# A change to a kernel

A Trainium2 kernel in raw Bass. Each change is traced through the code before it is run; then its result is given, and at the end why.

## The inputs

From the reference program:

~~~python
kernel_name = 'mk_adj_preln_d2_adj_64_abb032'
_drawn_inputs = setup_inputs
def setup_inputs(seed: int = 0):
    np.random.seed(seed)
    _w = jnp.asarray
    def _rec_inputs():
        import jax
        import jax.numpy as jnp
        _gk = jax.random.key(seed)
        x = -0.006082 + 1.001 * jax.random.normal(jax.random.fold_in(_gk, 1), (8192, 64), jnp.float32)
        _a = jax.random.bernoulli(jax.random.fold_in(_gk, 2), 0.000976562, (8192, 8192))
        _a = jnp.logical_or(_a, jnp.swapaxes(_a, -1, -2))
        _a = jnp.logical_or(_a, jnp.eye(8192, dtype=bool))
        adj = _a.astype(jnp.int32)
        return x, adj
    x, adj = _rec_inputs()
    def _L0_gnn_setup():
        import jax, jax.numpy as jnp
        import numpy as np
        ALPHA = 0.2
        NEG_INF = -9000000000000000.0
        key = jax.random.key(seed)
        k1, k2, k3, k4 = jax.random.split(key, 4)
        N, F_IN, F_OUT = (1024, 64, 64)
        h = jax.random.normal(k1, (N, F_IN), dtype=jnp.float32)
        adj = jax.random.randint(k2, (N, N), 0, 2, dtype=jnp.int32)
        lim_W = 1.414 * np.sqrt(6.0 / (F_IN + F_OUT))
        W = jax.random.uniform(k3, (F_IN, F_OUT), minval=-lim_W, maxval=lim_W, dtype=jnp.float32)
        lim_a = 1.414 * np.sqrt(6.0 / (2 * F_OUT + 1))
        a = jax.random.uniform(k4, (2 * F_OUT, 1), minval=-lim_a, maxval=lim_a, dtype=jnp.float32)
        return {'h': h, 'adj': adj, 'W': W, 'a': a}
    _L0_gnn_all = _L0_gnn_setup()
    _L0_gnn_in = {k: v for k, v in _L0_gnn_all.items() if k in ('W', 'a', )}
    del _L0_gnn_all
    def _L1_gnn_setup():
        import jax, jax.numpy as jnp
        import numpy as np
        N = 8192
        F_IN = 64
        F_OUT = 64
        ALPHA = 0.2
        NEG_INF = -9000000000000000.0
        key = jax.random.key(seed)
        k1, k2, k3, k4 = jax.random.split(key, 4)
        h = jax.random.normal(k1, (N, F_IN), dtype=jnp.float32)
        adj = jax.random.randint(k2, (N, N), 0, 2, dtype=jnp.int32)
        W = jax.random.normal(k3, (F_OUT, F_IN), dtype=jnp.float32) * (1.0 / np.sqrt(F_IN))
        a = jax.random.normal(k4, (2 * F_OUT,), dtype=jnp.float32) * (1.0 / np.sqrt(2 * F_OUT))
        return {'h': h, 'adj': adj, 'W': W, 'a': a}
    _L1_gnn_all = _L1_gnn_setup()
    _L1_gnn_in = {k: v for k, v in _L1_gnn_all.items() if k in ('W', 'a', )}
    del _L1_gnn_all
    return {
        "x": x,
        "adj": adj,
        "L0_gnn_W": _L0_gnn_in["W"],
        "L0_gnn_a": _L0_gnn_in["a"],
        "L1_gnn_W": _L1_gnn_in["W"],
        "L1_gnn_a": _L1_gnn_in["a"],
    }
def setup_inputs(seed=0):
    import zlib
    import numpy as np
    out = dict(_drawn_inputs(seed))
    spreads = {}
    factors = {}
    for name, (base, spread) in spreads.items():
        noise = np.random.default_rng([zlib.crc32(name.encode()), seed]).standard_normal(out[name].shape)
        drawn = base * np.exp(spread * noise) if base else spread * noise
        out[name] = jnp.asarray(drawn.astype(out[name].dtype))
    for name, factor in factors.items():
        out[name] = (out[name] * factor).astype(out[name].dtype)
    return out
~~~

## The kernel

This version passes the check below. Parts that the changes do not touch are left out, as marked.

~~~python
from contextlib import ExitStack
import numpy as np
import concourse.bass as bass
from concourse import mybir
ALU = mybir.AluOpType
ACT = mybir.ActivationFunctionType
AX = mybir.AxisListType
F32 = mybir.dt.float32
BF16 = mybir.dt.bfloat16
FP16 = mybir.dt.float16
FP8 = mybir.dt.float8e4
I32 = mybir.dt.int32
U16 = mybir.dt.uint16
U8 = mybir.dt.uint8
P = 128
LEAK = 0.2
EPS = 1e-5
BITS = 16
MARK = 0x40
MARKS = 0x4040
STEEP = 1e20
SPREAD = 12.0
# ... lines 23 to 28 stand in the diff
    GT = 4
    GROUP = GT * P
    GROUPS = N // GROUP
    GTS = (4, 8)
    LGROUPS = tuple(TILES // gt for gt in GTS)
    CTS = (8, 4)
    CHUNKS = tuple(TILES // ct for ct in CTS)
    UTS = (32, 16)
    UNPACKED = 2
    CPU = 4
    BLOCK = CTS[0] * GTS[0] * P
    LAYER = (0, LGROUPS[0] * CHUNKS[0])
    WPT = P // BITS
    LW = 1024
    LT = LW // P
    STEPS = N // LW
    GSTEPS = GT * STEPS
    PACE = GSTEPS // CHUNKS[0]
    AHEAD = 6 * PACE
# ... lines 48 to 50 left out
    H = F + 1
    PARTS = 2
    PIECE = PARTS * H
    COLS = (0, PIECE, 2 * PIECE, 3 * PIECE)
    TOP = 2.0 ** 14
    QT = TILES // 4
# ... lines 57 to 59 left out
    TOG = 4
# ... lines 61 to 65 left out
    FINISH = 6
# ... lines 67 to 71 left out
    def words_at(c, limit):
        done = [s + 1 for s in range(AHEAD + (c - 2) * PACE, AHEAD + (c - 1) * PACE) if (s + 1) % STEPS == 0]
# ... lines 74 to 91 left out
    def chunk(L, g, c):
        return g * CHUNKS[L] + (LAYER[L] + c)
    def where(L, r, e, side):
        if L == 0:
            return r, e
        q = 2 * r + e
        early = q < 3 * OWN_BANKS
        return q // 3 + (6 if early and side else 0), q % 3
    def last_in_bank(L, r, side):
        bank = where(L, r, 1, side)[0]
        return max(k for k in range(GTS[L]) if bank in (where(L, k, 0, side)[0], where(L, k, 1, side)[0]))
    with ExitStack() as ctx:
        def sb(name, shape, dt):
            return ctx.enter_context(nc.sbuf_tensor(name, shape, dt))
        def sem(name):
            return ctx.enter_context(nc.semaphore(name))
        x1 = nc.dram_tensor("x1_scratch", (N, F), F32)
# ... lines 109 to 111 left out
        psum = ctx.enter_context(nc.psum_tensor("psum", [P, 8, 512], F32))
# ... lines 113 to 138 left out
        wrow = sb("wrow", [F, 2, F], F32)
        wcol = sb("wcol", [F, 2, F], F32)
        acol = sb("acol", [F, 2, 2], F32)
        waug = sb("waug", [P, 2, 2, F + 2], F32)
        ones = sb("ones", [P, P], F32)
        mean = sb("mean", [P, TILES], F32)
        var = sb("var", [P, TILES], F32)
        std = sb("std", [P, TILES], F32)
        rstd = sb("rstd", [P, TILES], F32)
        sd = sb("sd", [P, TILES, 2], F32)
# ... lines 149 to 157 stand in the diff
        minus_d = sb("minus_d", [P, TILES], F32)
        bits = [work.rearrange("p (s j i) -> p s j i", s=UNPACKED, j=ut) for ut in UTS]
        tog = [toggle.rearrange("p (s j i) -> p s j i", s=TOG, j=ct) for ct in CTS]
        stage_f = stream.rearrange("p s w -> p (s w)").bitcast(F32)
        big = GTS[1]
# ... lines 163 to 172 left out
        sums_of = (sums0, sums1)
        total_of = (total0, total1)
        x_tiles = (x_tile0, x_tile1)
        y_tiles = (y_tile0, y_tile1)
        hneg_of = (hneg0, hneg1)
        th_of = (th0, th1)
        ex_of = (ex0, ex1)
        tmp_of = (tmp0, tmp1)
        rden_of = (rden0, rden1)
# ... lines 182 to 185 left out
        wh = work_f[:, 0:TILES * F].rearrange("p (t f) -> p t f", t=TILES)
# ... lines 187 to 199 left out
        LC = 8
        vlow = toggle[:, :].bitcast(F32).rearrange("p (c j) -> p c j", j=LW)
        vhigh = work_f[:, TILES * F:2 * TILES * F].rearrange("p (c j) -> p c j", j=LW)
        scores = [vlow[:, c, :] if c < LC // 2 else vhigh[:, c - LC // 2, :] for c in range(LC)]
        nat = natural.rearrange("p s w -> p (s w)").bitcast(U8)
        adj_chunk = nat[:, 0:4 * LW].bitcast(I32)
        masked_d = nat[:, 0:4 * LW].bitcast(F32)
        d_row = nat[:, 4 * LW:8 * LW].bitcast(F32)
        leaked = d_row
# ... lines 209 to 211 left out
        chunk_max = small[:, 2 * P:2 * P + LC]
        chunk_sum = small[:, 2 * P + LC:2 * P + 2 * LC]
        col = [small[:, 3 * P + k:3 * P + k + 1] for k in range(6)]
        s_cur, row_max, row_leak, minus_max, row_sum, row_inv = col
# ... lines 216 to 219 left out
        const_dve = sem("const_dve")
# ... lines 221 to 232 left out
        wh_mm = sem("wh_mm")
        s_turn = sem("s_turn")
        s_copied = sem("s_copied")
# ... lines 236 to 242 stand in the diff
        exp_ready = sem("exp_ready")
        whmean_mm = sem("whmean_mm")
        seed_step = sem("seed_step")
# ... lines 246 to 256 left out
        chunk_used = sem("chunk_used")
# ... lines 258 to 260 left out
        bank_done = sem("bank_done")
        bank_free = sem("bank_free")
        sums_free = sem("sums_free")
        neg_ready = sem("neg_ready")
        tanh_ready = sem("tanh_ready")
        finish_step = sem("finish_step")
# ... lines 267 to 272 stand in the diff
        gen_d_turn = pair("gen_d_turn")
        gen_d_copied = pair("gen_d_copied")
        gen_d_stored = pair("gen_d_stored")
        gen_x_in = pair("gen_x_in")
        gen_in = pair("gen_in")
        gen_masked = pair("gen_masked")
        gen_scores = pair("gen_scores")
        gen_probs = pair("gen_probs")
# ... lines 281 to 283 left out
        gen_neg = pair("gen_neg")
        gen_tanh = pair("gen_tanh")
        gen_y = pair("gen_y")
# ... lines 287 to 292 stand in the diff
            with eng.If(flag_value > 0):
                body()
        def settled(eng):
            eng.sem_inc(apart, 1)
        adj_t = adj.rearrange("(r p) (l w) -> r p l w", p=P, w=LW)
        block = ctx.enter_context(nc.Block())
        src_of = [x, x1[:, :]]
        dst_of = [x1[:, :], out]
        @block.sync
        def _(sp):
            sp.dma_start(wrow[:, 0, :], w0).then_inc(const_in, 16)
            sp.dma_start(wrow[:, 1, :], w1).then_inc(const_in, 16)
# ... lines 305 to 315 left out
            def move(L, g):
                gg = g + L * LGROUPS[0]
                gt = GTS[L]
                src = src_of[L].rearrange("(t p) f -> p t f", p=P)
                dst = dst_of[L].rearrange("(t p) f -> p t f", p=P)
                if not (isinstance(g, int) and gg == 0):
                    sp.wait_ge(finish_step, gg * FINISH)
                settled(sp)
                sp.dma_start(x_tiles[L][:, :, :], src[:, bass.ds(g * gt, gt), :]).then_inc(xt_in, 16)
                sp.wait_ge(y_ready, gg + 1)
                settled(sp)
                sp.dma_start(dst[:, bass.ds(g * gt, gt), :], y_tiles[L][:, :, :]).then_inc(y_stored, 16)
                sp.wait_ge(y_stored, (gg + 1) * 16)
                settled(sp)
            def load_row(L, g):
                gg = g + L * LGROUPS[0]
                rows = GTS[L] * P
# ... lines 333 to 335 left out
                sp.dma_start(into[:, g % 2, :] if isinstance(g, int) else into[:, bass.ds(g % 2, 1), :].rearrange("p o i -> p (o i)"),
                             s_dram[L:L + 1, bass.ds(g * rows, rows)].to_broadcast((P, rows))).then_inc(row_in, 16)
            def general(L):
# ... lines 339 to 341 left out
                with sp.Fori(0, TILES) as r:
                    sp.dma_start(x_gen, src_of[L].rearrange("(t p) f -> t p f", p=P)[bass.ds(r, 1)]
                                 .rearrange("t p f -> (t p) f")).then_inc(gen_x_in[L], 16)
                    for c in range(LC):
                        sp.wait_ge(gen_masked[L], r * LC + (c + 1))
                        settled(sp)
                        sp.dma_start(adj_chunk, adj_t[bass.ds(r, 1), :, c, :].rearrange("r p w -> (r p) w")
                                     ).then_inc(gen_in[L], 16)
                        sp.dma_start(d_row, d_dram[L:L + 1, c * LW:(c + 1) * LW].to_broadcast((P, LW))
                                     ).then_inc(gen_in[L], 16)
# ... lines 352 to 357 left out
            def replace(L, q0, q1, nth):
                rows = slice(q0 * QT * P, q1 * QT * P)
                sp.dma_start(dst_of[L][rows, :], y_general[L][rows, :]).then_inc(gen_fixed[L], 16)
                sp.wait_ge(gen_fixed[L], 16 * nth)
            load_x(0, 0, 4)
            sp.wait_ge(const_dve, 4)
# ... lines 364 to 368 left out
            with sp.Fori(2, GROUPS) as g:
                sp.wait_ge(masks_ready, (g - 1) * CHUNKS[0])
# ... lines 371 to 373 left out
            sp.wait_ge(conv, GROUPS * GSTEPS + STAGES)
# ... lines 375 to 384 left out
            with sp.Fori(2, LGROUPS[1]) as g:
                sp.wait_ge(masks_ready, (g - 1) * CHUNKS[1] + LAYER[1])
                settled(sp)
# ... lines 388 to 394 stand in the diff
            act.sem_inc(stored, 2)
            act.sem_inc(bank_free, GT)
            def store_words(g, k):
                r = g * GT + k
                act.wait_ge(packed, (r + 1) * STEPS + NAT)
                settled(act)
                nc.scalar.copy(words[:, :, bass.ds(r * WPT, WPT)],
                               psum[:, 4 + k % 2, 0:TILES * WPT].rearrange("p (t w) -> p t w", t=TILES)
# ... lines 403 to 409 left out
            def root(L, span):
# ... lines 411 to 413 left out
                nc.scalar.activation(std[:, t], var[:, t], ACT.Sqrt).then_inc(std_ready, 1)
            def rectify(L, b0, b1):
                for b in range(b0, b1):
                    act.wait_ge(turned, L * GROUPS + b + 1)
# ... lines 418 to 421 left out
            def prepare(L):
                act.wait_ge(s_turn, L + 1)
                nc.scalar.copy(s_turned, psum[0:TILES, TURN[L], 0:P]).then_inc(s_copied, 1)
# ... lines 425 to 428 left out
                nc.scalar.activation(uv[:, 1, :], zc[:, 3, :], ACT.Exp).then_inc(exp_ready, 1)
# ... lines 430 to 464 left out
            def signs(L, g, c):
# ... lines 466 to 470 left out
                for j in range(CTS[L] - own_tiles(L, g, c)):
                    t = c * CTS[L] + j
                    ins = nc.scalar.activation(tog[L][:, c % TOG, j, :], row, ACT.Relu,
                                               scale=STEEP, bias=steep_d[:, t:t + 1])
                ins.then_inc(sign_ready, 1)
            def take_sums(L, g, side):
                gt = GTS[L]
                act.wait_ge(sums_free, g + (L * LGROUPS[0] + 1))
                for r in range(gt):
                    last = last_in_bank(L, r, side)
                    if last < gt - 1:
                        act.wait_ge(bank_done, g * (gt - 1) + (L * LGROUPS[0] * (GTS[0] - 1) + last + 1))
                    else:
                        act.wait_ge(chunk_used, chunk(L, g, CHUNKS[L] - 1) + (TOG + 1))
                    settled(act)
                    for e in range(2):
                        bank, third = where(L, r, e, side)
                        ins = nc.scalar.activation(sums_of[L][:, r, PARTS * e:PARTS * (e + 1), :].rearrange("p k h -> p (k h)"),
                                                   psum[:, bank, COLS[third]:COLS[third + 1]], ACT.Copy,
                                                   scale=uv[:, e, bass.ds(g * GTS[L] + r, 1)])
                    ins.then_inc(bank_free, 1)
            def tanh(L, g):
                act.wait_ge(neg_ready, g + (L * LGROUPS[0] + 1))
                settled(act)
                nc.scalar.activation(th_of[L][:, :, :], hneg_of[L][:, :, :], ACT.Tanh, scale=0.5)
                nc.scalar.activation(ex_of[L][:, :, :], hneg_of[L][:, :, :], ACT.Exp).then_inc(tanh_ready, 1)
            def group(L, g, limit, first, side=0):
                act.wait_ge(row_in, (g + (L * LGROUPS[0] + 1)) * 16)
                for c in range(CHUNKS[L]):
# ... lines 500 to 503 left out
                    if not first:
                        if L == 0 and c == 1:
                            take_sums(0, g - 1, 0)
                        if L == 0 and c == 5:
                            tanh(0, g - 1)
                        if L == 1 and c == 2:
                            take_sums(1, g - 1, 1 - side)
                        if L == 1 and c == 13:
                            tanh(1, g - 1)
            act.wait_ge(const_dve, 2)
# ... lines 514 to 519 stand in the diff
            with act.Fori(1, GROUPS - 2) as g:
                group(0, g, ALL, False)
            group(0, GROUPS - 2, GSTEPS, False)
            group(0, GROUPS - 1, 0, False)
            take_sums(0, GROUPS - 1, 0)
            square_of(1, 0)
            square_of(1, 1)
            tanh(0, GROUPS - 1)
# ... lines 528 to 533 left out
            rectify(1, EARLY * QB, GROUPS)
            prepare(1)
            group(1, 0, 0, True)
            with act.Fori(0, LGROUPS[1] // 2 - 1) as h:
# ... lines 538 to 545 stand in the diff
            pool.wait_ge(const_pool, 1)
            nc.gpsimd.affine_select(out=ident[:, :], in_=ident[:, :], compare_op=ALU.not_equal, fill=1.0, base=0,
                                    pattern=[[-1, P]], channel_multiplier=1).then_inc(const_pool, 1)
            def load_adj(row_tile, first_step, steps=range(STEPS)):
                for s in steps:
                    slot = s % STAGES
                    pool.wait_ge(conv, first_step + (s + 1))
                    pool.dma_start(stage[:, slot, :], adj_t[bass.ds(row_tile, 1), :, s, :].rearrange("r p w -> (r p) w")
                                 ).then_inc(stage_in[slot], 16)
            def reduce_tops(L):
                pool.wait_ge(dmax_part, L + 1)
                nc.gpsimd.partition_all_reduce(top[:, :], tops[:, :], P,
                                               bass.bass_isa.ReduceOp.max).then_inc(dmax_ready, 1)
# ... lines 559 to 568 left out
        def _(dve):
            dve.sem_inc(conv, STAGES)
            dve.sem_inc(wh_free, 2)
            dve.sem_inc(parts_ready[0], 2)
            dve.sem_inc(parts_ready[1], 2)
            dve.sem_inc(sums_free, 1)
            links = [0]
            def link(ins):
                links[0] += 1
                ins.then_inc(chain, 1)
                dve.wait_ge(chain, links[0])
            def constants():
# ... lines 581 to 584 left out
                nc.vector.memset(seed_w[:, :], 0.0).then_inc(const_dve, 1)
# ... lines 586 to 592 left out
                link(nc.vector.tensor_reduce(packing_sum, hot.rearrange("p (b w e) -> p w b e", b=8, w=WPT), AX.XY,
                                             ALU.add))
                nc.vector.tensor_copy(pack_w[:, :], packing_sum).then_inc(const_dve, 1)
                dve.wait_ge(const_pe, 1)
                nc.vector.tensor_copy(wcol[:, :, :], psum[0:F, 0, 0:2 * F].rearrange("p (l f) -> p l f", l=2)
                                      ).then_inc(const_dve, 1)
                dve.wait_ge(const_pe, 2)
# ... lines 600 to 605 stand in the diff
                nc.vector.tensor_scalar(natural[:, s % NAT, :], stage[:, s % STAGES, :], 0.0, None,
                                        ALU.is_gt).then_inc(conv, 1)
            def centre(L, q):
                t = slice(q * QT, (q + 1) * QT)
                dve.wait_ge(x_in[q], 16 * (L + 1))
                link(nc.vector.tensor_reduce(mean[:, t], xall[L][:, t, :], AX.X, ALU.add))
                link(nc.vector.tensor_scalar(mean[:, t], mean[:, t], -1.0 / F, None, ALU.mult))
                nc.vector.tensor_tensor(xall[L][:, t, :], xall[L][:, t, :],
                                        mean[:, t].unsqueeze(2).to_broadcast((P, QT, F)),
                                        ALU.add).then_inc(centred, 1)
            def spread_of(L, q):
                t = slice(q * QT, (q + 1) * QT)
                dve.wait_ge(squared, 4 * L + q + 1)
                nc.vector.tensor_reduce(var[:, t], square[L][q], AX.X, ALU.add).then_inc(var_sums, 1)
            def variance(L, span):
# ... lines 621 to 623 left out
                nc.vector.tensor_scalar(var[:, t], var[:, t], 1.0 / F, EPS, ALU.mult, ALU.add).then_inc(var_ready, 1)
# ... lines 625 to 633 left out
            def take_wh(L, i):
                for k in range(QB):
# ... lines 636 to 638 left out
                    dve.wait_ge(wh_mm, b + (L * GROUPS + 1))
                    got = psum[:, PROJ[L] + k % 2, 0:GT * (F + 2)].rearrange("p (t f) -> p t f", t=GT)
                    t = bass.ds(b * GT, GT)
                    nc.vector.tensor_tensor(wh[:, t, :], got[:, :, 0:F],
                                            rstd[:, t].unsqueeze(2).to_broadcast((P, GT, F)), ALU.mult)
# ... lines 644 to 672 stand in the diff
                link(nc.vector.tensor_scalar(zc[:, 1, :], zc[:, 0, :], LEAK, None, ALU.mult))
                link(nc.vector.tensor_tensor(newton[:, :], zc[:, 0, :], zc[:, 1, :], ALU.max))
                nc.vector.tensor_tensor(zc[:, 2, :], zc[:, 0, :], newton[:, :], ALU.subtract)
# ... lines 676 to 678 left out
                nc.vector.tensor_scalar(uv[:, :, :], uv[:, :, :], shift[:, 3:4], None, ALU.mult)
                link(nc.vector.tensor_scalar(dg[:, :, :], dg[:, :, :], shift[:, 2:3], None, ALU.mult))
                dve.sem_inc(factors, 1)
# ... lines 682 to 686 left out
                def split(i):
                    for e in range(2):
                        dve.wait_ge(parts_ready[e], i * 2 + (L * SPLITS + 2))
                    for k in range(2):
                        t = bass.ds((i * 2 + k) * SB, SB)
                        for e in range(2):
                            nc.vector.tensor_tensor(rest[:, e, k, :, :], wh[:, t, :],
                                                    dg[:, e, t].unsqueeze(2).to_broadcast((P, SB, F)),
                                                    ALU.mult).then_inc(scaled[e], 1)
# ... lines 696 to 710 left out
            def plant(L, n):
                if n == 0:
                    dve.wait_ge(whmean_mm, L + 1)
                    nc.vector.tensor_reduce(seed[:, 0:F], psum[:, PROJ[L] + 1, 0:8 * F].rearrange("p (t f) -> p f t", t=8),
                                            AX.X, ALU.add).then_inc(seed_step, 1)
                else:
                    dve.wait_ge(seed_step, L * 8 + n)
                if n == 1:
                    nc.vector.tensor_scalar(seed[:, 0:F], seed[:, 0:F], SEED / N, None, ALU.mult).then_inc(seed_step, 1)
# ... lines 720 to 723 left out
                if n in (5, 7):
                    ins = nc.vector.scalar_tensor_tensor(seed_sum[:, :], seed_part[:, :], ident[:, n // 2 - 1:n // 2],
                                                         seed_sum[:, :], ALU.mult, ALU.add)
# ... lines 727 to 729 left out
                    nc.vector.tensor_tensor(seed[:, :], seed[:, :], seed_part[:, :], ALU.subtract).then_inc(seed_step, 1)
                if n == 8:
                    for k in range(3):
# ... lines 733 to 770 stand in the diff
                    link(nc.vector.tensor_scalar(y_gen, psum[:, 2, 0:F], row_inv, None, ALU.mult))
                    nc.vector.tensor_scalar(hneg0[:, 0, :], y_gen, 0.0, None, ALU.min).then_inc(gen_neg[L], 1)
                    dve.wait_ge(gen_tanh[L], r + 1)
                    link(nc.vector.tensor_scalar(hneg0[:, 0, :], th0[:, 0, :], -0.5, 0.5, ALU.mult, ALU.add))
                    link(nc.vector.reciprocal(hneg0[:, 0, :], hneg0[:, 0, :]))
                    link(nc.vector.tensor_tensor(hneg0[:, 0, :], hneg0[:, 0, :], th0[:, 0, :], ALU.mult))
# ... lines 777 to 780 left out
                    dve.sem_inc(gen_y[L], 1)
                    assert done[0] == GEN_STEPS, done[0]
            def unpack(L, g, u):
                n = chunk(L, g, (u - 1) * CPU)
                if not (isinstance(g, int) and n <= 0):
                    dve.wait_ge(chunk_used, n + TOG)
                gt, ut = GTS[L], UTS[L]
                half = CPU * BLOCK
# ... lines 789 to 798 left out
            def own_signs(L, g, c):
                dve.wait_ge(chunk_used, chunk(L, g, c) + 1)
                dve.wait_ge(row_in, (g + (L * LGROUPS[0] + 1)) * 16)
# ... lines 802 to 808 left out
            def masks(L, g, c, between):
# ... lines 810 to 819 left out
                if c % CPU == 0:
                    dve.wait_ge(unpacked, g * (CHUNKS[L] // CPU) + ((LAYER[L] + c) // CPU + 1))
# ... lines 822 to 828 left out
            def finish(L, g, step):
                gg = g + L * LGROUPS[0]
                gt = GTS[L]
                before = gg * FINISH
                parts4, sum1, inv, h, hn = sums_of[L], total_of[L], rden_of[L], tmp_of[L], hneg_of[L]
                if step == 0:
                    dve.wait_ge(bank_free, g * gt + (L * TILES + gt + GT))
                    nc.vector.tensor_tensor(parts4[:, :, 0:2, :], parts4[:, :, 0:2, :], parts4[:, :, 2:4, :],
                                            ALU.add).then_inc(finish_step, 1)
                if step == 1:
                    dve.wait_ge(finish_step, before + 1)
                    nc.vector.tensor_tensor(sum1[:, :, :], parts4[:, :, 0, :], parts4[:, :, 1, :],
                                            ALU.add).then_inc(finish_step, 1)
                if step == 2:
                    dve.wait_ge(finish_step, before + 2)
                    dve.sem_inc(sums_free, 1)
                    nc.vector.reciprocal(inv[:, :, :], sum1[:, :, F:H]).then_inc(finish_step, 1)
                if step == 3:
                    dve.wait_ge(finish_step, before + 3)
                    nc.vector.tensor_tensor(h[:, :, :], sum1[:, :, 0:F], inv[:, :, :].to_broadcast((P, gt, F)),
                                            ALU.mult).then_inc(finish_step, 1)
                if step == 4:
                    dve.wait_ge(finish_step, before + 4)
                    nc.vector.tensor_scalar(hn[:, :, :], h[:, :, :], 0.0, None, ALU.min).then_inc(neg_ready, 1)
                if step == 5:
                    dve.wait_ge(tanh_ready, gg + 1)
                    nc.vector.scalar_tensor_tensor(hn[:, :, :], ex_of[L][:, :, :], 1.0, th_of[L][:, :, :], ALU.add,
                                                   ALU.mult).then_inc(finish_step, 1)
                if step == 6:
                    dve.wait_ge(xt_in, (gg + 1) * 16)
                    nc.vector.scalar_tensor_tensor(h[:, :, :], h[:, :, :], 0.0, x_tiles[L][:, :, :], ALU.max,
                                                   ALU.add).then_inc(finish_step, 1)
                if step == 7:
                    dve.wait_ge(finish_step, before + FINISH)
# ... lines 863 to 868 stand in the diff
                        finish(0, g, k)
                    if c == 4 and k < 2:
                        finish(0, g, 3 + k)
                    if c == 6 and k > 0:
                        finish(0, g, 4 + k)
                    if c == 7 and k == 0:
                        finish(0, g, 7)
# ... lines 876 to 884 left out
            def group(L, g, limit, first):
                if L == 0:
                    dve.wait_ge(stored, g * GT + (GT + 2))
                for c in range(CHUNKS[L]):
# ... lines 889 to 893 left out
                                convert((g + 1) * (GSTEPS // 8), s)
                        if not first:
                            finish_between(L, g - 1, c, k)
# ... lines 897 to 902 stand in the diff
            spread_of(0, 1)
            centre(0, 3)
            spread_of(0, 2)
# ... lines 906 to 935 left out
            invert_std(1, 1)
            take_wh(1, EARLY)
            prepare(1)
# ... lines 939 to 946 stand in the diff
            pe.sem_inc(chunk_used, TOG)
            def constants():
                pe.wait_ge(const_in, 96)
                pe.wait_ge(const_pool, 2)
                for l in range(2):
                    ins = nc.tensor.transpose(psum[0:F, 0, l * F:(l + 1) * F], wrow[:, l, :], ident[0:F, 0:F])
                ins.then_inc(const_pe, 1)
                pe.wait_ge(const_dve, 3)
# ... lines 955 to 961 stand in the diff
                k = s // STEPS
                pe.wait_ge(conv, step + (STAGES + 1))
                if s % STEPS == 0:
                    pe.wait_ge(stored, g * GT + k + 1)
                settled(pe)
# ... lines 967 to 972 left out
            def prepare(L):
# ... lines 974 to 981 left out
                def project(b):
                    pe.wait_ge(ht_ready, L * GROUPS + b + 1)
                    pe.wait_ge(wh_free, L * GROUPS + b + 1)
# ... lines 985 to 1004 left out
                pe.wait_ge(wh_free, 2 + (L + 1) * GROUPS)
                nc.tensor.transpose(psum[0:TILES, TURN[L], 0:P], sd[:, :, 0], ident[:, :]).then_inc(s_turn, 1)
# ... lines 1007 to 1036 left out
            def seed_bank(L, g, r, side):
                for e in range(2):
                    bank, third = where(L, r, e, side)
                    if third == 0:
                        last = last_in_bank(L, r, side)
# ... lines 1042 to 1050 left out
            def group(L, g, limit, side=0):
                for c in range(CHUNKS[L]):
# ... lines 1053 to 1058 left out
                    for r in range(GTS[L]):
                        if c == 0:
                            seed_bank(L, g, r, side)
                        for j in range(CTS[L]):
                            t = c * CTS[L] + j
                            for e, mask in ((0, tog[L][:, c % TOG, j, r * P:(r + 1) * P]),
                                            (1, bits[L][:, (c // CPU) % UNPACKED, (c % CPU) * CTS[L] + j, r * P:(r + 1) * P])):
                                bank, third = where(L, r, e, side)
# ... lines 1067 to 1094 left out
def kernel(**inputs):
# ... lines 1096 to 1100 left out
    for name in _INS:
        a = np.ascontiguousarray(inputs[name])
        arrays[f"in_{name}_dram"] = a
        args.append(nc.dram_tensor(f"in_{name}_dram", a.shape, _mybir.dt.from_np(a.dtype), kind="ExternalInput").ap())
    args.append(nc.dram_tensor("out_dram", inputs["x"].shape, _mybir.dt.float32, kind="ExternalOutput").ap())
# ... lines 1106 to 1108 left out
~~~

## The check

Each version is built for the chip and then run in the instruction-level simulator with its race detector on. The run must end, and the outputs must be finite and agree with the reference within bounds. A version can fail by a data race, a semaphore race, a deadlock, NaN or inf, wrong values, a read of memory that it has not written, or a refusal by the build. The simulator fills memory that was never written with NaN and refuses most reads of bytes that still belong to an earlier tile.

## Change 1, to the kernel above

~~~diff
--- before.py
+++ after.py
@@ -23,6 +23,7 @@
 TALL = 16.0
 SEED = 2.0 ** -80
 FAR = 1e30
+ABOVE = 1.0001
 def gat2_kernel(nc, x, adj, w0, a0, w1, a1, out):
     N, F = x.shape
     TILES = N // P
@@ -149,9 +150,11 @@
         dg = sb("dg", [P, 2, TILES], F32)
         uv = sb("uv", [P, 2, TILES], F32)
         steep_d = sb("steep_d", [P, TILES], F32)
-        tops = sb("tops", [P, 3], F32)
-        top = sb("top", [P, 3], F32)
-        block_top = sb("block_top", [P, GROUPS], F32)
+        tops = sb("tops", [P, 2], F32)
+        top = sb("top", [P, 2], F32)
+        wsq = sb("wsq", [F, 2, F], F32)
+        wnorm = sb("wnorm", [P, 2], F32)
+        tall = sb("tall", [P, 2], F32)
         beyond = sb("beyond", [P, 2], F32)
         unsafe = sb("unsafe", [P, 2], I32)
         shift = sb("shift", [P, 4], F32)
@@ -236,7 +239,10 @@
         s_stored = sem("s_stored")
         factors = sem("factors")
         wh_free = sem("wh_free")
-        tops_found = sem("tops_found")
+        wsq_ready = sem("wsq_ready")
+        wnorm_mm = sem("wnorm_mm")
+        wnorm_ready = sem("wnorm_ready")
+        tall_ready = sem("tall_ready")
         dmax_part = sem("dmax_part")
         dmax_ready = sem("dmax_ready")
         exp_in = sem("exp_in")
@@ -267,6 +273,12 @@
         y_ready = sem("y_ready")
         xt_in = sem("xt_in")
         y_stored = sem("y_stored")
+        tail_act = sem("tail_act")
+        tail_dve = sem("tail_dve")
+        tail_step = sem("tail_step")
+        tail_neg = sem("tail_neg")
+        tail_tanh = sem("tail_tanh")
+        tail_y = sem("tail_y")
         def pair(name):
             return [sem(f"{name}_{l}") for l in range(2)]
         unsafe_ready = sem("unsafe_ready")
@@ -287,6 +299,14 @@
         gen_y_stored = pair("gen_y_stored")
         gen_fixed = pair("gen_fixed")
         gen_step = pair("gen_step")
+        LAST = LGROUPS[1] - 1
+        TAIL = GTS[1] // 2
+        def tail_row_done(eng, r):
+            last = last_in_bank(1, r, 1)
+            if last < GTS[1] - 1:
+                eng.wait_ge(bank_done, LAST * (GTS[1] - 1) + (LGROUPS[0] * (GTS[0] - 1) + last + 1))
+            else:
+                eng.wait_ge(chunk_used, chunk(1, LAST, CHUNKS[1] - 1) + (TOG + 1))
         def when_unsafe(eng, L, body):
             eng.wait_ge(unsafe_ready, L + 1)
             flag_value = eng.value_load(unsafe[0:1, L:L + 1], min_val=0, max_val=2)
@@ -388,7 +408,15 @@
                 load_row(1, g)
                 move(1, g - 2)
             move(1, LGROUPS[1] - 2)
-            move(1, LGROUPS[1] - 1)
+            sp.wait_ge(finish_step, (LGROUPS[0] + LAST) * FINISH)
+            sp.dma_start(x_tiles[1][:, :, :], src_of[1].rearrange("(t p) f -> p t f", p=P)[:, LAST * GTS[1]:TILES, :]
+                         ).then_inc(xt_in, 16)
+            for h in range(2):
+                t0 = LAST * GTS[1] + h * TAIL
+                sp.wait_ge(tail_y, h + 1)
+                sp.dma_start(dst_of[1].rearrange("(t p) f -> p t f", p=P)[:, t0:t0 + TAIL, :],
+                             y_tiles[1][:, h * TAIL:(h + 1) * TAIL, :]).then_inc(y_stored, 16)
+            sp.wait_ge(y_stored, (LGROUPS[0] + LAST + 2) * 16)
             when_unsafe(sp, 1, lambda: replace(1, 0, 4, 1))
         @block.scalar
         def _(act):
@@ -514,6 +542,8 @@
             for q in range(4):
                 square_of(0, q)
             root(0, 0)
+            act.wait_ge(wnorm_ready, 1)
+            nc.scalar.activation(tall[:, :], wnorm[:, :], ACT.Sqrt, scale=ABOVE * F).then_inc(tall_ready, 1)
             rectify(0, 0, GROUPS)
             prepare(0)
             group(0, 0, ALL, True)
@@ -538,8 +568,18 @@
                 group(1, h * 2 + 1, 0, False, 1)
                 group(1, h * 2 + 2, 0, False, 0)
             group(1, LGROUPS[1] - 1, 0, False, 1)
-            take_sums(1, LGROUPS[1] - 1, 1)
-            tanh(1, LGROUPS[1] - 1)
+            act.wait_ge(sums_free, LAST + (LGROUPS[0] + 1))
+            for r in range(GTS[1]):
+                tail_row_done(act, r)
+                bank, third = where(1, r, 0, 1)
+                nc.scalar.activation(sums_of[1][:, r, 0:PARTS, :].rearrange("p k h -> p (k h)"),
+                                     psum[:, bank, COLS[third]:COLS[third + 1]], ACT.Copy,
+                                     scale=uv[:, 0, LAST * GTS[1] + r:LAST * GTS[1] + r + 1]).then_inc(tail_act, 1)
+            for h in range(2):
+                rows = slice(h * TAIL, (h + 1) * TAIL)
+                act.wait_ge(tail_neg, h + 1)
+                nc.scalar.activation(th_of[1][:, rows, :], hneg_of[1][:, rows, :], ACT.Tanh, scale=0.5)
+                nc.scalar.activation(ex_of[1][:, rows, :], hneg_of[1][:, rows, :], ACT.Exp).then_inc(tail_tanh, 1)
         @block.gpsimd
         def _(pool):
             nc.gpsimd.memset(ident[:, :], 0.0).then_inc(const_pool, 1)
@@ -600,6 +640,8 @@
                 nc.vector.tensor_copy(waug[0:F, :, 0, F:F + 2], psum[0:F, 1, 0:4].rearrange("p (l k) -> p l k", l=2))
                 nc.vector.tensor_copy(waug[0:F, 0, 0, 0:F], wrow[:, 0, :])
                 nc.vector.tensor_copy(waug[0:F, 1, 0, 0:F], wcol[:, 1, :]).then_inc(const_dve, 1)
+                nc.vector.tensor_tensor(wsq[:, 0, :], wrow[:, 0, :], wrow[:, 0, :], ALU.mult)
+                nc.vector.tensor_tensor(wsq[:, 1, :], wcol[:, 1, :], wcol[:, 1, :], ALU.mult).then_inc(wsq_ready, 1)
             def convert(eights, s):
                 dve.wait_ge(stage_in[s % STAGES], (eights + (s // STAGES + 1)) * 16)
                 dve.wait_ge(packed, eights * 8 + (s + 1))
@@ -644,29 +686,25 @@
                     nc.vector.tensor_tensor(sd[:, t, :], got[:, :, F:F + 2],
                                             rstd[:, t].unsqueeze(2).to_broadcast((P, GT, 2)),
                                             ALU.mult).then_inc(wh_free, 1)
-                    dve.wait_ge(wh_free, b + (L * GROUPS + 3))
-                    ins = nc.vector.tensor_reduce(block_top[:, bass.ds(b, 1)], wh[:, t, :], AX.XY, ALU.max,
-                                                  apply_absolute_value=True)
-                ins.then_inc(tops_found, 1)
             def prepare(L):
                 dve.wait_ge(wh_free, 2 + (L + 1) * GROUPS)
-                dve.wait_ge(tops_found, (L + 1) * 4)
                 link(nc.vector.tensor_scalar(minus_d[:, :], sd[:, :, 1], -1.0, None, ALU.mult))
                 nc.vector.tensor_reduce(tops[:, 0:1], sd[:, :, 1], AX.X, ALU.max)
-                nc.vector.tensor_reduce(tops[:, 2:3], minus_d[:, :], AX.X, ALU.max)
-                nc.vector.tensor_reduce(tops[:, 1:2], block_top[:, :], AX.X, ALU.max).then_inc(dmax_part, 1)
+                nc.vector.tensor_reduce(tops[:, 1:2], minus_d[:, :], AX.X, ALU.max).then_inc(dmax_part, 1)
                 if L == 0:
                     for s in range(20, 28):
                         convert(0, s)
                 nc.vector.tensor_scalar(steep_d[:, :], sd[:, :, 1], STEEP, None, ALU.mult)
+                if L == 0:
+                    dve.wait_ge(tall_ready, 1)
                 dve.wait_ge(dmax_ready, L + 1)
                 nc.vector.tensor_scalar(shift[:, 0:1], top[:, 0:1], -1.0, None, ALU.mult)
                 nc.vector.tensor_scalar(shift[:, 1:2], top[:, 0:1], -LEAK, None, ALU.mult)
-                link(nc.vector.tensor_scalar(shift[:, 3:4], top[:, 1:2], 1.0, 1.0 / TOP, ALU.max, ALU.mult))
+                link(nc.vector.tensor_scalar(shift[:, 3:4], tall[:, L:L + 1], 1.0, 1.0 / TOP, ALU.max, ALU.mult))
                 nc.vector.reciprocal(shift[:, 2:3], shift[:, 3:4])
-                link(nc.vector.tensor_tensor(beyond[:, 0:1], top[:, 0:1], top[:, 2:3], ALU.add))
+                link(nc.vector.tensor_tensor(beyond[:, 0:1], top[:, 0:1], top[:, 1:2], ALU.add))
                 nc.vector.tensor_scalar(beyond[:, 0:1], beyond[:, 0:1], SPREAD, None, ALU.is_gt)
-                link(nc.vector.tensor_scalar(beyond[:, 1:2], top[:, 1:2], TALL, None, ALU.is_gt))
+                link(nc.vector.tensor_scalar(beyond[:, 1:2], tall[:, L:L + 1], TALL, None, ALU.is_gt))
                 nc.vector.tensor_tensor(unsafe[:, L:L + 1], beyond[:, 0:1], beyond[:, 1:2], ALU.add
                                         ).then_inc(unsafe_ready, 1)
                 link(nc.vector.tensor_scalar(zc[:, 0, :], sd[:, :, 0], top[:, 0:1], None, ALU.add))
@@ -733,38 +771,50 @@
                         ins = nc.vector.tensor_copy(seed_w[:, COLS[k]:COLS[k] + H], seed_sum[:, :])
                     ins.then_inc(seed_ready, 1)
                     nc.vector.memset(seed[:, F:H], SEED)
-            GEN_STEPS = 5 * LC + 6 + 3 * LC + 3 + 7
+            GEN_STEPS = 5 * LC + 6 + 3 * LC + LC + 2 + 7
+            HALF = LC // 2
             def general(L):
                 dve.sem_inc(gen_masked[L], 1)
                 with dve.Fori(0, TILES) as r:
                     done = [0]
-                    def link(ins):
+                    def link(ins, rolled=0):
                         done[0] += 1
                         ins.then_inc(gen_step[L], 1)
-                        dve.wait_ge(gen_step[L], r * GEN_STEPS + done[0])
-                    for c in range(LC):
-                        dve.wait_ge(gen_in[L], r * (LC * 32) + (c + 1) * 32)
-                        link(nc.vector.tensor_scalar(scores[c], adj_chunk, 0, None, ALU.is_gt))
-                        link(nc.vector.tensor_tensor(masked_d, scores[c], d_row, ALU.mult))
-                        link(nc.vector.tensor_scalar(scores[c], scores[c], FAR, -FAR, ALU.mult, ALU.add))
-                        link(nc.vector.tensor_tensor(scores[c], scores[c], masked_d, ALU.add))
-                        dve.sem_inc(gen_masked[L], 1)
-                        link(nc.vector.tensor_reduce(chunk_max[:, c:c + 1], scores[c], AX.X, ALU.max))
+                        dve.wait_ge(gen_step[L], rolled + (r * GEN_STEPS + done[0]))
+                    def quarter_of(region, c):
+                        return region[:, bass.ds(c, 1), :].rearrange("p o j -> p (o j)")
+                    for half, region in enumerate((vlow, vhigh)):
+                        with dve.Fori(0, HALF) as c:
+                            score = quarter_of(region, c)
+                            dve.wait_ge(gen_in[L], r * (LC * 32) + (c * 32 + (half * HALF + 1) * 32))
+                            link(nc.vector.tensor_scalar(score, adj_chunk, 0, None, ALU.is_gt), c * 5)
+                            link(nc.vector.tensor_tensor(masked_d, score, d_row, ALU.mult), c * 5)
+                            link(nc.vector.tensor_scalar(score, score, FAR, -FAR, ALU.mult, ALU.add), c * 5)
+                            link(nc.vector.tensor_tensor(score, score, masked_d, ALU.add), c * 5)
+                            dve.sem_inc(gen_masked[L], 1)
+                            link(nc.vector.tensor_reduce(chunk_max[:, bass.ds(c + half * HALF, 1)], score, AX.X, ALU.max),
+                                 c * 5)
+                        done[0] += 5 * (HALF - 1)
                     link(nc.vector.tensor_copy(s_cur, sd[:, bass.ds(r, 1), 0]))
                     link(nc.vector.tensor_reduce(row_max, chunk_max, AX.X, ALU.max))
                     link(nc.vector.tensor_tensor(row_max, row_max, s_cur, ALU.add))
                     link(nc.vector.tensor_scalar(row_leak, row_max, LEAK, None, ALU.mult))
                     link(nc.vector.tensor_tensor(row_max, row_max, row_leak, ALU.max))
                     link(nc.vector.tensor_scalar(minus_max, row_max, -1.0, None, ALU.mult))
-                    for c in range(LC):
-                        link(nc.vector.tensor_scalar(scores[c], scores[c], s_cur, None, ALU.add))
-                        link(nc.vector.tensor_scalar(leaked, scores[c], LEAK, None, ALU.mult))
-                        link(nc.vector.tensor_tensor(scores[c], scores[c], leaked, ALU.max))
-                        dve.sem_inc(gen_scores[L], 1)
-                    for c in range(LC):
-                        dve.wait_ge(gen_probs[L], r * LC + (c + 1))
-                        ins = nc.vector.tensor_reduce(chunk_sum[:, c:c + 1], scores[c], AX.X, ALU.add)
-                    link(ins)
+                    for half, region in enumerate((vlow, vhigh)):
+                        with dve.Fori(0, HALF) as c:
+                            score = quarter_of(region, c)
+                            link(nc.vector.tensor_scalar(score, score, s_cur, None, ALU.add), c * 3)
+                            link(nc.vector.tensor_scalar(leaked, score, LEAK, None, ALU.mult), c * 3)
+                            link(nc.vector.tensor_tensor(score, score, leaked, ALU.max), c * 3)
+                            dve.sem_inc(gen_scores[L], 1)
+                        done[0] += 3 * (HALF - 1)
+                    for half, region in enumerate((vlow, vhigh)):
+                        with dve.Fori(0, HALF) as c:
+                            dve.wait_ge(gen_probs[L], r * LC + (c + half * HALF + 1))
+                            link(nc.vector.tensor_reduce(chunk_sum[:, bass.ds(c + half * HALF, 1)], quarter_of(region, c),
+                                                         AX.X, ALU.add), c)
+                        done[0] += HALF - 1
                     link(nc.vector.tensor_reduce(row_sum, chunk_sum, AX.X, ALU.add))
                     link(nc.vector.reciprocal(row_inv, row_sum))
                     dve.wait_ge(gen_mm[L], (r + 1) * LC + 1)
@@ -863,6 +913,51 @@
                     if not (isinstance(g, int) and gg == 0):
                         dve.wait_ge(y_stored, gg * 16)
                     nc.vector.tensor_tensor(y_tiles[L][:, :, :], hn[:, :, :], h[:, :, :], ALU.add).then_inc(y_ready, 1)
+            tail_order = []
+            def tail_rows(h):
+                for r in range(h * TAIL, (h + 1) * TAIL):
+                    tail_row_done(dve, r)
+                    bank, third = where(1, r, 1, 1)
+                    nc.vector.tensor_scalar(sums_of[1][:, r, PARTS:2 * PARTS, :].rearrange("p k h -> p (k h)"),
+                                            psum[:, bank, COLS[third]:COLS[third + 1]],
+                                            uv[:, 1, LAST * GTS[1] + r:LAST * GTS[1] + r + 1], None, ALU.mult
+                                            ).then_inc(tail_dve, 1)
+            def tail(h, step):
+                rows = slice(h * TAIL, (h + 1) * TAIL)
+                parts4, sum1, inv, ht1, hn = (sums_of[1][:, rows], total_of[1][:, rows], rden_of[1][:, rows], tmp_of[1][:, rows],
+                                              hneg_of[1][:, rows])
+                def counts(ins):
+                    tail_order.append((h, step))
+                    ins.then_inc(tail_step, 1)
+                def wait_step(k):
+                    dve.wait_ge(tail_step, tail_order.index((h, k)) + 1)
+                if step == 0:
+                    dve.wait_ge(tail_act, (h + 1) * TAIL)
+                    dve.wait_ge(tail_dve, (h + 1) * TAIL)
+                    counts(nc.vector.tensor_tensor(parts4[:, :, 0:2, :], parts4[:, :, 0:2, :], parts4[:, :, 2:4, :], ALU.add))
+                if step == 1:
+                    wait_step(0)
+                    counts(nc.vector.tensor_tensor(sum1, parts4[:, :, 0, :], parts4[:, :, 1, :], ALU.add))
+                if step == 2:
+                    wait_step(1)
+                    counts(nc.vector.reciprocal(inv, sum1[:, :, F:H]))
+                if step == 3:
+                    wait_step(2)
+                    counts(nc.vector.tensor_tensor(ht1, sum1[:, :, 0:F], inv.to_broadcast((P, TAIL, F)), ALU.mult))
+                if step == 4:
+                    wait_step(3)
+                    nc.vector.tensor_scalar(hn, ht1, 0.0, None, ALU.min).then_inc(tail_neg, 1)
+                if step == 5:
+                    dve.wait_ge(xt_in, (LGROUPS[0] + LGROUPS[1]) * 16)
+                    counts(nc.vector.scalar_tensor_tensor(ht1, ht1, 0.0, x_tiles[1][:, rows, :], ALU.max, ALU.add))
+                if step == 6:
+                    dve.wait_ge(tail_tanh, h + 1)
+                    counts(nc.vector.scalar_tensor_tensor(hn, ex_of[1][:, rows, :], 1.0, th_of[1][:, rows, :], ALU.add,
+                                                          ALU.mult))
+                if step == 7:
+                    wait_step(6)
+                    dve.wait_ge(y_stored, (LGROUPS[0] + LAST) * 16)
+                    nc.vector.tensor_tensor(y_tiles[1][:, rows, :], hn, ht1, ALU.add).then_inc(tail_y, 1)
             def finish_between(L, g, c, k):
                 if L == 0:
                     if c == 3:
@@ -897,6 +992,9 @@
                     masks(L, g, c, between)
             constants()
             centre(0, 0)
+            dve.wait_ge(wnorm_mm, 1)
+            nc.vector.tensor_reduce(wnorm[:, :], psum[:, 6, 0:2 * F].rearrange("p (l f) -> p l f", l=2), AX.X, ALU.max
+                                    ).then_inc(wnorm_ready, 1)
             centre(0, 1)
             spread_of(0, 0)
             centre(0, 2)
@@ -939,8 +1037,19 @@
             group(1, 0, 0, True)
             with dve.Fori(1, LGROUPS[1]) as g:
                 group(1, g, 0, False)
-            for step in (0, 1, 2, 3, 4, 6, 5, 7):
-                finish(1, LGROUPS[1] - 1, step)
+            dve.wait_ge(sums_free, LAST + (LGROUPS[0] + 1))
+            tail_rows(0)
+            for step in range(2):
+                tail(0, step)
+            tail_rows(1)
+            for step in range(2, 5):
+                tail(0, step)
+                tail(1, step - 2)
+            for step in range(5, 8):
+                tail(1, step - 2)
+                tail(0, step)
+            for step in range(6, 8):
+                tail(1, step)
         @block.tensor
         def _(pe):
             pe.sem_inc(packed, NAT)
@@ -955,7 +1064,9 @@
                 nc.tensor.matmul(psum[0:F, 1, 0:2], wcol[:, 0, :], acol[:, 0, :], start=True, stop=True)
                 nc.tensor.matmul(psum[0:F, 1, 2:4], wrow[:, 1, :], acol[:, 1, :], start=True, stop=True
                                  ).then_inc(const_pe, 1)
-                pe.wait_ge(const_dve, 4)
+                pe.wait_ge(wsq_ready, 1)
+                nc.tensor.matmul(psum[:, 6, 0:2 * F], ones[0:F, :], wsq[:, :, :].rearrange("p l f -> p (l f)"),
+                                 start=True, stop=True).then_inc(wnorm_mm, 1)
                 pe.wait_ge(waug_twice, 16)
             def pack(g, s):
                 step = g * GSTEPS + s
~~~

### Trace

1. Hunks in order.
- `ABOVE`; `tops`/`top` shrink to [P,2]; `block_top` goes; `wsq` [64,2,64], `wnorm`, `tall` [P,2] arrive.
- `tops_found` is replaced by `wsq_ready`, `wnorm_mm`, `wnorm_ready`, `tall_ready`; six `tail_*` semaphores arrive.
- `LAST`, `TAIL`, `tail_row_done`.
- SP: the last `move` becomes one load and two half stores.
- ACT: Sqrt into `tall`; the last `take_sums` keeps only e=0; `tanh` runs in halves.
- DVE: `wsq` products; the `block_top` reduce goes; `prepare` reads `tall`; `general` loops are rolled; `tail_rows` (e=1 from PSUM) and `tail`; the `wnorm` reduce from bank 6.
- PE: `const_dve` wait 4 becomes `wsq_ready`, plus a matmul into bank 6.

2. Constants. TILES=64, GROUPS=16, LGROUPS=(16,8), CHUNKS=(8,16), LAYER=(0,128), LAST=7, TAIL=4, PIECE=130, COLS=(0,130,260,390).

3. The norm path.
- `wsq` is written after the `const_dve` increment on the last `waug` copy. Its inputs `wrow` and `wcol` were already read by the copies just above. A wait on `wsq_ready` therefore covers what `pe.wait_ge(const_dve, 4)` covered.
- The matmul takes `ones[0:F, :]` (K=64, M=128) and `wsq` (64×128) and writes 128 fp32 columns of bank 6, inside one bank. The writer of `ones` is in lines left out.
- DVE waits `wnorm_mm`, ACT waits `wnorm_ready`, DVE waits `tall_ready` in `prepare(0)`. PE's waits before the matmul are all met inside DVE's `constants()`, so no cycle forms.
- Is bank 6 reused early by PE before the reduce? `TURN` and `PROJ` are left out, so the bank's other users cannot be listed.
- Value: each normalised row has norm at most 8, so |wh| ≤ 8·‖column‖ = sqrt(64·wnorm). For L0, elements are uniform within ±0.306, the column square sum is about 64·0.031=2.0, the maximum near 2.6, and `tall` ≈ 13. For L1 the sum is about 1, the maximum near 1.5, and `tall` ≈ 10. Both sit under TALL=16, so `tall` does not raise the `unsafe` flag.

4. Removed `block_top` block. It took with it `dve.wait_ge(wh_free, b + (L * GROUPS + 3))` and the `tops_found` wait. `prepare` still opens with `dve.wait_ge(wh_free, 2 + (L + 1) * GROUPS)`: 18 for L0, 34 for L1, which covers every `sd` and `wh` write. `top[:, 1:2]` now holds the maximum of `minus_d`, and `beyond[:, 0:1]` reads that column, so the indices match.

5. Rolled `general`. GEN_STEPS = 40+6+24+8+2+7 = 87; the old value 80 had 3 where the new has LC+2=10, matching seven more links.
- First loop, half 0: c=0 waits r·87+1..5, c=3 waits 16..20. `done` then becomes 5+15=20, and half 1 starts at 21 and ends at 40.
- `gen_in`: half 1, c=0 waits r·256+160, the old (4+1)·32.
- The third loop adds 1+3 per half. The totals agree with the assert.
This body sits behind `when_unsafe` and runs only with the flag set; whether the `SPREAD` test fires cannot be computed from the code.

6. SP tail counts. `finish_step` 23·6=138 is reached by `finish(1, 6)` inside DVE's group 7. The load takes `xt_in` to 24·16=384, the value step 5 of `tail` waits for. `y_stored` stands at 368 after `move(1, 6)`, and two stores reach 400 = 25·16. `tail` step 7 waits for 368, already met. The two stores share a semaphore, but the only later wait is for the full 400.

7. DVE tail order: rows(0), (0,0), (0,1), rows(1), (0,2), (1,0), (0,3), (1,1), (0,4), (1,2), (1,3), (0,5), (1,4), (0,6), (1,5), (0,7), (1,6), (1,7).
- Each `wait_step` index exists when traced: (1,1) needs (1,0), (1,4) needs (1,3), (0,7) needs (0,6).
- Step 5 rewrites `ht1` with no `wait_step`. For h=0, (0,3) was waited in (0,4); for h=1, (1,3) was waited in (1,4). Both step 3 writes are covered.
- Step 7 reads `ht1` from step 5; `wait_step(6)` counts past (0,5) and (1,5), since both precede step 6 in `tail_order`.
- `tail_neg` reaches 1 at (0,4), ACT answers with `tail_tanh`, and (0,6) proceeds. ACT's copies depend only on PE and `sums_free` ≥ 24 (1 plus 23 finishes). The tail has no deadlock.

8. PSUM banks in the tail. `where(1, r, e, 1)` gives q=2r+e, bank q//3, plus 6 for early q; `OWN_BANKS` is left out, but the offset moves whole banks and does not change which q share one.
- r=0: e=0 is q=0, e=1 is q=1, both in bank group 0, columns 0–130 and 130–260.
- r=1: q=2 in group 0, q=3 in group 1.
- r=3: q=6 and q=7, both group 2. r=6: q=12 and q=13, both group 4.
Before the change, `take_sums` read both e on ACT alone. Now ACT reads `where(1, r, 0, 1)` and DVE reads `where(1, r, 1, 1)`, over all 128 partitions.

9. What orders the two engines there? Both call `tail_row_done(eng, r)` with the same threshold. For r=0, `last_in_bank` looks at bank group 0 and returns 1, so both wait for `bank_done` ≥ 49+48+2 = 99. Both also wait `sums_free` ≥ 24. ACT's copy increments `tail_act`, but `tail_rows` never waits on it; `dve.wait_ge(tail_act, (h + 1) * TAIL)` appears only in `tail` step 0, after DVE's four PSUM reads. ACT never waits on `tail_dve`. So ACT's read of columns 0–130 and DVE's read of columns 130–260 of one bank are released by the same increment. The Trainium skill, PSUM — Partial Sum Buffer, states that two different engines on one bank and quadrant collide, a ScalarE read with a VectorE read included, even on disjoint columns. This is an unordered pair on one bank, repeated for r=3 and r=6, and across rows (ACT's q=2 against DVE's q=1).

10. PE against the tail reads. For r=1, `last_in_bank` uses only the e=1 bank (group 1, last row 2, threshold 100), which also covers group 0. For r=2, e=1 is q=5, group 1, last 2; e=0 is q=4, same group. r=7 waits `chunk_used` ≥ 7·16+128+15+5 = 260, the end of PE's work. PE writes stay clear of these reads. SBUF targets are disjoint: ACT writes parts 0:2 and DVE parts 2:4 of `sums_of[1]`.

11. Operand legality. DVE's `tensor_scalar` has one PSUM input and an fp32 pointer scalar from `uv` in SBUF; the Sqrt takes an immediate scale. Both are allowed.

12. Weighing. Counts, values and the rolled loops hold. The one fault the printed lines show is the missing order between ACT's and DVE's reads of a shared PSUM bank in the tail, present on every schedule from r=0. A build refusal of nested `Fori` with `bass.ds` is possible but rests on nothing printed. The forecast is a data race reported as a PSUM bank conflict in the last group of layer 1.

Verdict before the run: it fails with a data race (chance of passing: 27 in 100).

### Result

The version failed with a data race.

~~~text
PsumBankConflict: PSUM bank conflict (core 0): Activation READ(psum) and the earlier DVE READ(psum) both use PSUM bank 6, partitions 0-31, and nothing orders them: the earlier instruction is DVE instruction #2169 and engine Activation is only synchronized with DVE instructions through #2168.
Prior Instruction I-5035 : DVE TensorScalarPtr wait:S[bank_done]>=99 out=[dt.float32@stream_set+2178:[[8192, 128], [1, 130]]] in=[dt.float32@psum_set+3202:[[4096, 128], [1, 130]], dt.float32@uv_set+120:[[128, 128], [1, 1]]] op0=AluOpType.mult reverse0=False op1=AluOpType.bypass reverse1=False apply_transpose=False is_tensor_scalar_addr=False is_scalar_tensor_tensor=False is_tensor_tensor_scan=False negate_second_output=False  update:S[tail_dve]++1
Current Instruction I-2264 : ACT Activation wait:S[bank_done]>=99 out=[dt.float32@stream_set+2048:[[8192, 128], [1, 130]]] in=[dt.float32@psum_set+3072:[[4096, 128], [1, 130]], 0, dt.float32@uv_set+56:[[128, 128], [1, 1]], 0] func=ActivationFunctionType.Copy  update:S[tail_act]++1
~~~

## Trying a fix

Step 9 found it: the read of columns 0 to 130 (`tail_act`) and that of 130 to 260 (`tail_dve`) share bank 6 and start on the same `bank_done` 99. A `tail_act` wait of `last_in_bank` + 1 per row frees every shared bank.

~~~diff
--- before.py
+++ after.py
@@ -918,4 +918,5 @@
                 for r in range(h * TAIL, (h + 1) * TAIL):
                     tail_row_done(dve, r)
+                    dve.wait_ge(tail_act, last_in_bank(1, r, 1) + 1)
                     bank, third = where(1, r, 1, 1)
                     nc.vector.tensor_scalar(sums_of[1][:, r, PARTS:2 * PARTS, :].rearrange("p k h -> p (k h)"),
~~~

DVE rows 0 to 7 wait for `tail_act` 2, 3, 3, 5, 6, 6, 8, 8, past ACT's last read of each bank, so ACT always reads a bank first. ACT's eight copies wait only for PE and `sums_free`, so no cycle forms. The increments beyond a count follow the counted ones on one engine. What remains is a fault hidden behind this one, in the half stores or the unsafe branch. Chance of passing: 84 in 100.

The patched version passed the check.

The run confirms that one wait per row orders the two readers; no run tested a row's wait alone, and the patched version was not run on a chip. The patch cures the fault: each shared bank is now read by ACT first. It gives up part of the overlap, since DVE can no longer read a shared bank before ACT is through with it. Row 7's wait adds nothing to row 6's. The split of the drain and the half stores stay.

## Why change 1 failed

The rule comes from the Trainium skill, PSUM — Partial Sum Buffer: two engines on one bank and quadrant collide, read against read and disjoint columns included. A chip is harmed when the reads overlap: a collision error and wrong data. Before the change `take_sums` read both e on ACT alone, so queue order kept the two reads of a bank apart.

The trace in hindsight. Steps 8 and 9 decided it. Step 3 is wrong in one clause: PE's waits before the matmul are not all met inside DVE's `constants()`, since `const_in` is raised by SP's loads and `const_pool` by GpSimd; its conclusion that no cycle forms stands, as the patched version passed. Step 9's list of repeats is short: r=2 (q=4 and 5, group 1) and r=5 (q=10 and 11, group 3) share a bank as well; the patch covers them too. The message settles for r=0 what step 8 left to the unprinted `OWN_BANKS`. Step 12's doubt about a build refusal of nested `Fori` is gone, since the kernel built. Step 3 left the writer of `ones` and bank 6's other users to unprinted lines; the patched version's run raised nothing there. Step 5 left open whether `general` executes. The trace named no second fault, and the patched version showed none.

To carry over. When a PSUM drain is divided between ScalarE and VectorE, map each piece to its bank and its 32-partition quadrants, and check that no bank and quadrant has both readers without a wait that orders them; disjoint columns of one bank do not separate them.
